# A change to a kernel

A Trainium2 kernel in Tile for eight cores. Each change is traced through the code before it is run; then its result is given, and at the end why.

## The inputs

From the reference program:

~~~python
kernel_name = 'mk_sandwich_d1_jaxref_r8_21e0ab'
~~~

The reference program's inputs, by name, type and shape, before any split over the cores:

~~~text
L0_attn_x: bfloat16 [4, 1024, 128]
L0_attn_Wq: bfloat16 [128, 128]
L0_attn_bq: bfloat16 [128]
L0_attn_Wk: bfloat16 [128, 128]
L0_attn_bk: bfloat16 [128]
L0_attn_Wv: bfloat16 [128, 128]
L0_attn_bv: bfloat16 [128]
L0_attn_Wo: bfloat16 [128, 128]
L0_attn_bo: bfloat16 [128]
L0_ffn_Wq: bfloat16 [128, 128]
L0_ffn_bq: bfloat16 [128]
L0_ffn_Wk: bfloat16 [128, 128]
L0_ffn_bk: bfloat16 [128]
L0_ffn_Wv: bfloat16 [128, 128]
L0_ffn_bv: bfloat16 [128]
L0_ffn_Wo: bfloat16 [128, 128]
L0_ffn_bo: bfloat16 [128]
L0_ffn_ln1_g: bfloat16 [128]
L0_ffn_ln1_b: bfloat16 [128]
L0_ffn_ln2_g: bfloat16 [128]
L0_ffn_ln2_b: bfloat16 [128]
L0_ffn_gate_w: bfloat16 [128, 8]
L0_ffn_gate_b: bfloat16 [8]
L0_ffn_W1: bfloat16 [8, 128, 512]
L0_ffn_b1: bfloat16 [8, 512]
L0_ffn_W2: bfloat16 [8, 512, 128]
L0_ffn_b2: bfloat16 [8, 128]
~~~

## The kernel

This version passes the check below. Parts that the changes do not touch are left out, as marked.

~~~python
import contextlib
import math
import ml_dtypes
import numpy as np
import concourse.bass as bass
from concourse import mybir
F32 = mybir.dt.float32
BF16 = mybir.dt.bfloat16
ALU = mybir.AluOpType
ACTF = mybir.ActivationFunctionType
ET = mybir.EngineType
I32 = mybir.dt.int32
GROUPS = [list(range(8))]
NB = 2
T = 1024
NQ = 256
KT = 8
H = 16
DH = 8
NE = 8
EPS = 1e-5
NEG = -1.0e30
SAFE = 75.0
EXCH = 4.0
SCALE = 1.0 / math.sqrt(DH)
def input_shard_spec():
    return {"L0_attn_x": ("core_a", None, None)}
# ... lines 28 to 75 left out
def kernel(tc, ins, outs):
# ... lines 77 to 79 left out
    A = lambda n: ins["L0_attn_" + n]
# ... lines 81 to 87 left out
    AX = mybir.AxisListType.X
    with contextlib.ExitStack() as es:
        cp = es.enter_context(tc.sbuf_pool(name="const", bufs=1))
        wp = es.enter_context(tc.sbuf_pool(name="work", bufs=2))
        sm = es.enter_context(tc.sbuf_pool(name="small", bufs=4))
        pp = es.enter_context(tc.sbuf_pool(name="probs", bufs=5))
        ps = es.enter_context(tc.psum_pool(name="ps", bufs=3))
        pa = es.enter_context(tc.psum_pool(name="pacc", bufs=1))
        pm = es.enter_context(tc.psum_pool(name="pmisc", bufs=1))
        es.enter_context(tc.manual_schedule())
        done = {("v", "a", 0, 3)}
        class Chain:
            def __init__(self, gen=None, keys=()):
                self.gen, self.keys, self.ct = gen, set(keys), 0.0
        class Clk:
            now = 0.0
            dve = 0.0
            cur = Chain()
            forced = False
        ck = Clk()
        side = []
        def spend(c, dve=False):
            ch = ck.cur
            t = max(ch.ct, ck.now)
            if dve:
                t = max(t, ck.dve)
                ck.dve = t + c
            ch.ct = t + c
        def run(ch):
            prev, ck.cur = ck.cur, ch
            try:
                next(ch.gen)
            except StopIteration:
                side.remove(ch)
            ck.cur = prev
        def step_side():
            for ch in list(side):
                while ch in side and ch.ct <= ck.now + 0.35:
                    run(ch)
        def drain_to(key):
            while key not in done:
                ch = next(c for c in side if key in c.keys)
                ck.forced = True
                run(ch)
                ck.forced = False
                if ck.cur.gen is None:
                    ck.now = max(ck.now, ch.ct)
        class Timed:
            def __init__(self, eng, cost, dve):
                self.eng, self.cost, self.dve = eng, cost, dve
            def __getattr__(self, name):
                fn = getattr(self.eng, name)
                if name in ("partition_id", "snap"):
                    return fn
                def call(*a, **k):
                    ap = k.get("in_", None) if "reduce" in name else k.get("out", None)
                    if ap is None:
                        ap = a[1] if "reduce" in name else a[0]
                    spend(self.cost(name, ap), self.dve)
                    return fn(*a, **k)
                return call
        def vcost(name, ap):
            if name == "bn_stats":
                return 0.21
            if name == "bn_aggr":
                return 0.08
            n = ap.free_size()
            return (66 + (n / 2 if n > 1024 else n)) / 960 + 0.03
        def gcost(name, ap):
            return 0.8 + 0.1 * ap.free_size() if ap.free_size() <= 16 else 0.5 + ap.free_size() * 0.002
        V_, GT = Timed(nc.vector, vcost, True), Timed(nc.gpsimd, gcost, False)
        G_, P_, A_ = nc.gpsimd, nc.tensor, nc.scalar
        def pe(c):
            spend(c + 0.3)
        def S(name="s"):
            return ps.tile([128, 1024], F32, tag="s", name=name)
        def M(name="m"):
            return pm.tile([128, 512], F32, tag="m", name=name)
        def Mb(name="mb"):
            return pm.tile([128, 1024], BF16, tag="m", name=name)
        def newacc():
            return pa.tile([128, 512], F32, tag="acc", name="acc")
        def accv(t):
            return t[:, 0:288].rearrange("p (q h c) -> p q h c", q=2, h=H)
        xt = [cp.tile([128, KT, 128], BF16, name=f"xt{b}") for b in range(NB)]
        def load_x(eng, b, hh):
            eng.dma_start(out=xt[b][:, 4 * hh : 4 * hh + 4, :],
                          in_=x[b, 512 * hh : 512 * hh + 512, :].rearrange("(k p) d -> p k d", p=128))
        warm = cp.tile([128, 8], F32, name="warm")
        zt = cp.tile([128, 512], BF16, name="zt")
        posr = cp.tile([128, T], BF16, name="posr")
        augK = cp.tile([128, 2, 8, 16], BF16, name="augK")
        augQ = cp.tile([128, 2, 8, 16], BF16, name="augQ")
        V_.memset(warm[:], 1.0)
        V_.memset(zt[:], 0.0)
        V_.memset(posr[:], 0.0)
        V_.memset(augK[:], 0.0)
        V_.memset(augQ[:], 0.0)
        brow = {l: cp.tile([1, 2, 8, 16], BF16, name="brow" + l) for l in "af"}
        for l in "af":
            V_.memset(brow[l][:], 0.0)
        A_.activation(out=warm[:, 0:1], in_=warm[:, 1:2], func=ACTF.Sqrt)
        hot = newacc()
        def heat(n):
            for _ in range(n):
                P_.matmul(hot[:, 0:512], lhsT=zt[:, 0:128], rhs=zt[:], start=True, stop=True)
        load_x(nc.sync, 0, 0)
        pid_s = nc.sync.partition_id()
        r_s = nc.sync.snap(pid_s % 4)
        perm = cp.tile([128, 160], BF16, name="perm")
        nc.sync.dma_start(out=perm[:], in_=perm_d[bass.ds(r_s, 1), :, :].rearrange("a p f -> (a p) f"))
        nc.sync.dma_start(out=posr[0:4, :], in_=pos_d[bass.ds(r_s, 1), :, :].rearrange("a p f -> (a p) f"))
        load_x(nc.sync, 0, 1)
        wr = {l + n: cp.tile([128, 128], BF16, name=l + n) for l in "af" for n in ("Wq", "Wk", "Wv", "Wo")}
        cb = cp.tile([128, 768], BF16, name="cb")
        cf = cp.tile([128, 20], F32, name="cf")
        A_.dma_start(out=wr["aWk"][:], in_=A("Wk")[:, :])
        A_.dma_start(out=wr["aWq"][:], in_=A("Wq")[:, :])
        A_.dma_start(out=cf[:], in_=cf_d[:, :])
        A_.dma_start(out=cb[:], in_=cb_d[:, :])
        G_.dma_start(out=augK[0:3, :, :, :].rearrange("p g h s -> p (g h s)"), in_=aug_d[:, :])
        G_.dma_start(out=augK[3:4, :, :, 0:8], in_=A("bk")[:].rearrange("(o g h d) -> o g h d", o=1, g=2, h=8))
        G_.dma_start(out=augQ[3:4, :, :, 0:8], in_=A("bq")[:].rearrange("(o g h d) -> o g h d", o=1, g=2, h=8))
        G_.dma_start(out=brow["a"][:, :, :, 0:8], in_=A("bk")[:].rearrange("(o g h d) -> o g h d", o=1, g=2, h=8))
        G_.dma_start(out=wr["aWv"][:], in_=A("Wv")[:, :])
        pid_v = V_.partition_id()
        g4_v = V_.snap((pid_v // 4) * 4)
        load_x(nc.sync, 1, 0)
        load_x(nc.sync, 1, 1)
        nc.sync.dma_start(out=wr["aWo"][:], in_=A("Wo")[:, :])
        rows = cp.tile([8, 128], BF16, name="rows")
        vecs = [A("bv"), Fi("bq"), Fi("bk"), Fi("bv")]
        for i, v in enumerate(vecs):
            nc.sync.dma_start(out=rows[i : i + 1, :], in_=v[:].unsqueeze(0))
        bcs = {}
        def load_bc(n, v):
            t = cp.tile([128, 128], BF16, name="bc" + n)
            nc.sync.dma_start(out=t[:], in_=v[:].unsqueeze(0).to_broadcast((128, 128)))
            bcs[n] = t
        nc.sync.dma_start(out=brow["f"][:, :, :, 0:8], in_=Fi("bk")[:].rearrange("(o g h d) -> o g h d", o=1, g=2, h=8))
        load_bc("abo", A("bo"))
        xo = [cp.tile([128, 2, 128], BF16, name=f"xo{b}") for b in range(NB)]
# ... lines 230 to 238 left out
        gb = cp.tile([128, NE], BF16, name="gb")
        nc.sync.dma_start(out=gb[:], in_=Fi("gate_b")[:].unsqueeze(0).to_broadcast((128, NE)))
        gw = cp.tile([128, NE], BF16, name="gw")
        nc.sync.dma_start(out=gw[:], in_=Fi("gate_w")[:, :])
        b2 = cp.tile([NE, 128], BF16, name="b2")
        nc.sync.dma_start(out=b2[:], in_=Fi("b2")[:, :])
        b1r = cp.tile([32, 128], BF16, name="b1r")
        nc.sync.dma_start(out=b1r[:], in_=Fi("b1")[:, :].rearrange("e (f p) -> (e f) p", p=128))
        w1 = cp.tile([128, NE, 512], BF16, name="w1")
        nc.sync.dma_start(out=w1[:], in_=Fi("W1")[:, :, :].rearrange("e d f -> d e f"))
        w2 = cp.tile([128, NE, 4, 128], BF16, name="w2")
# ... lines 250 to 252 left out
        wpad = {l + n: cp.tile([128, 2, 8, 16], BF16, name=f"{l}{n}p") for l in "af" for n in ("Wq", "Wk")}
        maskf = cp.tile([128, 8, NQ], BF16, name="maskf")
        mhalf = cp.tile([128, 8], F32, name="mhalf")
        ebase = cp.tile([128, 16], F32, name="ebase")
        Mexp = cp.tile([128, 2, 8, 16], BF16, name="Mexp")
        V = [[cp.tile([128, KT, H, 9], BF16, name=f"V{l}{b}") for b in range(NB)] for l in range(2)]
        Pd = {k: cp.tile([128, H, 128], BF16, name=f"Pd{k}") for k in (1, 2, 3)}
        for n in ("aWk", "aWq"):
            V_.memset(wpad[n][:], 0.0)
        G_.memset(V[0][0][:, :, :, 8:9], 1.0)
        G_.memset(mhalf[:], -0.5)
        G_.memset(ebase[:], math.e)
        quart = cp.tile([128, 2], F32, name="quart")
        G_.memset(quart[:], 0.25)
        ones = cp.tile([128, 1], BF16, name="ones")
        G_.memset(ones[:], 1.0)
        def pad_w(n):
            V_.tensor_copy(wpad[n][:, :, :, 0:8], wr[n][:].rearrange("p (g h d) -> p g h d", g=2, h=8))
        def stats(src, n):
            st = sm.tile([128, 8, 6], F32, tag="st", name="st")
            mv = sm.tile([128, 8, 2], F32, tag="mv", name="mv")
            for i in range(n):
                V_.bn_stats(out=st[:, i, :], in_=src(i))
            for i in range(n):
                V_.bn_aggr(out=mv[:, i, :], in_=st[:, i, :])
            return mv
        def rstd(mv, n, act=False):
            ve = sm.tile([128, 8], F32, tag="ve", name="ve")
            V_.tensor_scalar(out=ve[:, 0:n], in0=mv[:, 0:n, 1], scalar1=EPS, scalar2=None, op0=ALU.add)
            rs = sm.tile([128, 8], F32, tag="rs", name="rs")
            if act:
                sd = sm.tile([128, 8], F32, tag="sd", name="sd")
                A_.activation(out=sd[:, 0:n], in_=ve[:, 0:n], func=ACTF.Sqrt)
                V_.reciprocal(rs[:, 0:n], sd[:, 0:n])
            else:
                GT.tensor_tensor(out=rs[:, 0:n], in0=ve[:, 0:n], in1=mhalf[:, 0:n], op=ALU.pow)
            return rs
        def norm(dst, src, mv, rs, i, eng=None):
            (eng or V_).tensor_scalar(out=dst, in0=src, scalar1=mv[:, i, 0:1], scalar2=rs[:, i : i + 1], op0=ALU.subtract, op1=ALU.mult)
        def bc2(t):
            return t[:].unsqueeze(1).to_broadcast((128, 2, 128))
        def flat(t):
            return t[:].rearrange("p g h s -> p (g h s)")
        class St:
            pass
        def new_state(l, b):
            s = St()
            s.l, s.b = l, b
            s.Kp = wp.tile([128, 2, T], BF16, tag="Kp", name="Kp")
            s.qp = wp.tile([128, 2, NQ], BF16, tag="qp", name="qp")
            s.Qm = wp.tile([128, 2, 8, NQ], BF16, tag="Qm", name="Qm")
            s.V = V["af".index(l)][b]
            return s
        def mm_k(s, dst, g, kT, c0, n, stop_aug=False):
            P_.matmul(dst, lhsT=flat(wpad[s.l + "Wk"])[:, 128 * g : 128 * g + 128], rhs=kT[:, c0 : c0 + n],
                      start=True, stop=s.l == "f", skip_group_check=True)
            if s.l == "a":
                P_.matmul(dst, lhsT=flat(augK)[:, 128 * g : 128 * g + 128], rhs=posr[:, c0 : c0 + n], start=False, stop=True,
                          skip_group_check=True)
        def ev_k(s, eng, src, g, c0, n):
            o = s.Kp[:, g, c0 : c0 + n]
            if s.l == "f":
                V_.tensor_scalar(out=o, in0=src, scalar1=kbf[:, g : g + 1], scalar2=None, op0=ALU.add)
            elif eng is A_:
                A_.activation(out=o, in_=src, func=ACTF.Copy)
            else:
                eng.tensor_copy(o, src)
        def mm_q(s, dst, g, qT, c0, n, first):
            P_.matmul(dst, lhsT=flat(wpad[s.l + "Wq"])[:, 128 * g : 128 * g + 128], rhs=qT, start=first, stop=s.l == "f",
                      skip_group_check=True)
            if s.l == "a":
                P_.matmul(dst, lhsT=flat(augQ)[:, 128 * g : 128 * g + 128], rhs=posr[:, 0:n], start=False, stop=True,
                          skip_group_check=True)
        def ev_q(s, src, g, c0, n):
            b = cf[:, g : g + 1] if s.l == "a" else qbf[:, g : g + 1]
            V_.tensor_scalar(out=s.qp[:, g, c0 : c0 + n], in0=src, scalar1=SCALE, scalar2=b, op0=ALU.mult, op1=ALU.add)
        def mask_q(s, g, c0, n, eng=None):
            (eng or V_).tensor_tensor(out=s.Qm[:, g, :, c0 : c0 + n], in0=s.qp[:, g, c0 : c0 + n].unsqueeze(1).to_broadcast((128, 8, n)),
                                      in1=maskf[:, :, c0 : c0 + n], op=ALU.mult)
        def mm_v(s, dst, kT, kts):
            for i, kt in enumerate(kts):
                P_.matmul(dst[:, 128 * i : 128 * i + 128], lhsT=kT[:, 128 * kt : 128 * kt + 128], rhs=wr[s.l + "Wv"][:],
                          start=(i % 4 == 0), stop=True, skip_group_check=True)
        def ev_v(s, src, kts):
            n = len(kts)
            V_.tensor_copy(s.V[:, kts[0] : kts[0] + n, :, 0:8], src[:, 0 : 128 * n].rearrange("p (k h d) -> p k h d", k=n, h=H))
        kbm = {}
        def kbound(l):
            wk, br = flat(wpad[l + "Wk"]), brow[l][:].rearrange("p g h s -> p (g h s)")
            V_.tensor_scalar(out=br, in0=br, scalar1=1.0 / math.sqrt(128.0), scalar2=None, op0=ALU.mult)
            yield
            gp = M("gram")
            for g in range(2):
                c = slice(128 * g, 128 * g + 128)
                P_.matmul(gp[:, c], lhsT=wk[:, c], rhs=wk[:, c], start=g == 0, stop=False, skip_group_check=True)
                P_.matmul(gp[:, c], lhsT=br[:, c], rhs=br[:, c], start=False, stop=True, skip_group_check=True)
            pe(0.3)
            gm = wp.tile([128, 2, 128], BF16, tag="gm", name="gm")
            V_.tensor_tensor(out=gm[:], in0=gp[:, 0:256].rearrange("p (g c) -> p g c", g=2),
                             in1=cb[:, 640:768].unsqueeze(1).to_broadcast((128, 2, 128)), op=ALU.mult)
            yield
            hp = M("gram2")
            for g in range(2):
                P_.matmul(hp[:, 128 * g : 128 * g + 128], lhsT=gm[:, g, :], rhs=gm[:, g, :], start=g == 0, stop=True,
                          skip_group_check=True)
            pe(0.15)
            hc = wp.tile([128, 2, 128], F32, tag="hc", name="hc")
            hs = wp.tile([128, 2, 128], F32, tag="hs", name="hs")
            V_.tensor_copy(hc[:], hp[:, 0:256].rearrange("p (g c) -> p g c", g=2))
            V_.tensor_tensor(out=hs[:], in0=hc[:], in1=hc[:], op=ALU.mult)
            r = sm.tile([128, 2], F32, tag="r", name="r")
            V_.reduce_sum(r[:], hs[:], axis=AX)
            rb = sm.tile([128, 2], BF16, tag="rb", name="rb")
            V_.tensor_scalar(out=rb[:], in0=r[:], scalar1=1.0e30, scalar2=None, op0=ALU.min)
            yield
            tp = M("trace")
            P_.matmul(tp[:, 0:2], lhsT=cb[:, 640:768], rhs=rb[:], start=True, stop=True)
            pe(0.05)
            tr = sm.tile([128, 2], F32, tag="tr", name="tr")
            V_.tensor_copy(tr[:], tp[:, 0:2])
            pw = sm.tile([128, 2], F32, tag="pw", name="pw")
            GT.tensor_tensor(out=pw[:], in0=tr[:], in1=quart[:], op=ALU.pow)
            kbm[l] = cp.tile([128, 2, 8], BF16, name="kbm" + l)
            yield
            for g in range(2):
                V_.tensor_scalar(out=kbm[l][:, g, :], in0=cf[:, 11:19], scalar1=pw[:, g : g + 1], scalar2=256.0 * 1.1,
                                 op0=ALU.mult, op1=ALU.mult)
            done.add(("kb", l))
        def flag(s, c0, nq, between=None):
            drain_to(("kb", s.l))
            sq = wp.tile([128, 2, NQ], BF16, tag="sq", name="sq")
            V_.tensor_tensor(out=sq[:, :, 0:nq], in0=s.qp[:, :, c0 : c0 + nq], in1=s.qp[:, :, c0 : c0 + nq], op=ALU.mult)
            yield
            bp = M("bp")
            n = 0
            for g in range(2):
                for q in range(nq // 128):
                    P_.matmul(bp[:, 8 * n : 8 * n + 8], lhsT=sq[:, g, 128 * q : 128 * q + 128], rhs=kbm[s.l][:, g, :],
                              start=n == 0, stop=True, skip_group_check=True)
                    n += 1
            pe(0.1)
            if between:
                between()
            bm = sm.tile([128, 1], F32, tag="bm", name="bm")
            V_.reduce_max(bm[:], bp[:, 0 : 8 * n], axis=AX)
            bf = sm.tile([128, 1], BF16, tag="bf", name="bf")
            V_.tensor_scalar(out=bf[:], in0=bm[:], scalar1=SAFE * SAFE, scalar2=None, op0=ALU.is_gt)
            spend(0.1)
            yield
            cp_ = M("cnt")
            P_.matmul(cp_[0:1, 0:1], lhsT=bf[:], rhs=ones[:], start=True, stop=True)
            pe(0.05)
            s.fl = sm.tile([1, 1], I32, tag="fl", name="fl")
            V_.tensor_scalar(out=s.fl[:], in0=cp_[0:1, 0:1], scalar1=0.5, scalar2=None, op0=ALU.is_gt)
            spend(0.1)
        spec = [None]
        def branch(s, qts, nk, key):
            yield
            ahead = spec[0](key) if spec[0] and ck.forced else []
            rv = nc.values_load(s.fl[0:1, 0:1], engines=(ET.PE, ET.DVE),
                                skip_runtime_bounds_check_because="the flag is the result of a comparison")
            cur, ck.cur = ck.cur, Chain()
            keep = ck.dve
            with tc.If(rv > 0, preferred_fallthrough_block=False):
# ... lines 417 to 423 left out
            spend(0.6)
            done.add(key)
        def true_max(s, qt, nk):
            qs = slice(128 * qt, 128 * qt + 128)
            mx = sm.tile([128, 2, H], F32, tag="mx", name="mx")
            neg = None
            if s.l == "a":
                neg = wp.tile([128, T], F32, tag="neg", name="neg")
                pq = M("pq")
                po = wp.tile([128, 4, 32], BF16, tag="po", name="po")
                V_.tensor_copy(po[:], posr[:].rearrange("p (k c) -> p k c", c=128)[:, 4 * qt : 4 * qt + 4, 0:32])
                P_.matmul(pq[:, 0:1], lhsT=po[:].rearrange("p k c -> p (k c)"),
                          rhs=cb[:, 512:513], start=True, stop=True)
                pqs = sm.tile([128, 1], F32, tag="pqs", name="pqs")
                V_.tensor_copy(pqs[:], pq[:, 0:1])
                for c in range(nk // 512):
                    pk = M("pk")
                    P_.matmul(pk[:], lhsT=cb[:, 512:640], rhs=posr[:, 512 * c : 512 * c + 512], start=True, stop=True)
                    V_.tensor_scalar(out=neg[:, 512 * c : 512 * c + 512], in0=pk[:], scalar1=pqs[:, 0:1], scalar2=NEG,
                                     op0=ALU.is_gt, op1=ALU.mult)
            for h in range(H):
                for c in range(nk // 512):
# ... lines 446 to 449 left out
                    if s.l == "a":
                        sb = wp.tile([128, 512], F32, tag="scs", name="scs")
                        V_.tensor_tensor(out=sb[:], in0=sc[:], in1=neg[:, 512 * c : 512 * c + 512], op=ALU.add)
                        src = sb[:]
                    V_.reduce_max(mx[:, c, h : h + 1], src, axis=AX)
            for c in range(1, nk // 512):
                V_.tensor_tensor(out=mx[:, 0, :], in0=mx[:, 0, :], in1=mx[:, c, :], op=ALU.max)
            V_.tensor_scalar(out=Mexp[:, :, :, 14], in0=mx[:, 0, :].rearrange("p (g h) -> p g h", g=2), scalar1=-1.0,
                             scalar2=None, op0=ALU.mult)
            for g in range(2):
                mt = M("mt")
                P_.matmul(mt[:, 0:128], lhsT=flat(Mexp)[:, 128 * g : 128 * g + 128], rhs=ident, start=True, stop=True)
                V_.tensor_tensor(out=s.qp[:, g, qs], in0=s.qp[:, g, qs], in1=mt[:, 0:128], op=ALU.add)
        def transp_x(xn, tp):
            for i in range(4):
                P_.transpose(tp[:, 128 * i : 128 * i + 128], xn[:, i, :], perm[:, 0:128])
        def drain(gen):
            for _ in gen:
                pass
        def own(xT, hh, n):
            return xT[:].rearrange("p (k c) -> p k c", c=128)[:, 4 * hh : 4 * hh + n, 0:32]
        def act(eng_cost, **k):
            A_.activation(**k)
            ck.now += eng_cost
        st = {}
        s0 = st["a", 0] = new_state("a", 0)
        for n in ("aWk", "aWq"):
            pad_w(n)
        V_.tensor_copy(maskf[:, :, 0:128], cf[:, 3:11].unsqueeze(2).to_broadcast((128, 8, 128)))
        xT0 = wp.tile([128, T], BF16, tag="xT", name="xT")
        xn0 = [wp.tile([128, 4, 128], BF16, tag="xn", name="xn") for _ in range(2)]
        heat(8)
        kb = kbound("a")
        next(kb)
        next(kb)
        heat(7)
        mv0 = stats(lambda i: xt[0][:, i, :], 4)
        ve0 = sm.tile([128, 8], F32, tag="ve", name="ve")
        V_.tensor_scalar(out=ve0[:, 0:4], in0=mv0[:, 0:4, 1], scalar1=EPS, scalar2=None, op0=ALU.add)
        sd0 = sm.tile([128, 8], F32, tag="sd", name="sd")
        A_.activation(out=sd0[:, 0:4], in_=ve0[:, 0:4], func=ACTF.Sqrt)
        rs0 = sm.tile([128, 8], F32, tag="rs", name="rs")
        V_.reciprocal(rs0[:, 0:4], sd0[:, 0:4])
        A_.activation(out=warm[:, 2:3], in_=warm[:, 1:2], func=ACTF.Exp)
        for i in range(4):
            norm(xn0[0][:, i, :], xt[0][:, i, :], mv0, rs0, i)
        tp0 = Mb("tp")
        transp_x(xn0[0], tp0)
        A_.activation(out=xT0[:, 0:512], in_=tp0[:, 0:512], func=ACTF.Copy)
        next(kb)
        next(kb)
        qps = newacc()
        for g in range(2):
            mm_q(s0, qps[:, 128 * g : 128 * g + 128], g, own(xT0, 0, 4), 0, 128, g == 0)
        kps = [S("kps"), S("kps")]
        for g in range(2):
            mm_k(s0, kps[g][:, 0:512], g, xT0[:], 0, 512)
        for g in range(2):
            A_.activation(out=s0.qp[:, g, 0:128], in_=qps[:, 128 * g : 128 * g + 128], func=ACTF.Identity,
                          bias=cf[:, g : g + 1], scale=SCALE)
        for g in range(2):
            ev_k(s0, A_, kps[g][:, 0:512], g, 0, 512)
        vps = S("vps")
        mm_v(s0, vps, xT0, range(0, 4))
        mv1 = stats(lambda i: xt[0][:, 4 + i, :], 4)
        rs1 = rstd(mv1, 4)
        drain(kb)
        fl0 = flag(s0, 0, 128, lambda: mask_q(s0, 0, 0, 128))
        next(fl0)
        next(fl0)
        mask_q(s0, 1, 0, 128)
        drain(fl0)
        V_.tensor_copy(s0.V[:, 0:4, :, 0:8], vps[:, 0:512].rearrange("p (k h d) -> p k h d", k=4, h=H))
        for i in range(4):
            norm(xn0[1][:, i, :], xt[0][:, 4 + i, :], mv1, rs1, i)
        for k in (1, 2, 3):
            G_.memset(Pd[k][:, :, 0 : 32 * k], 0.0)
        G_.memset(V[0][1][:, :, :, 8:9], 1.0)
        G_.memset(Mexp[:], 0.0)
        def prep1_second():
            s, xT = s0, xT0
            yield
            tp = Mb("tp")
            transp_x(xn0[1], tp)
            pe(0.3)
            V_.tensor_copy(xT[:, 512:1024], tp[:, 0:512])
            V_.tensor_copy(maskf[:, :, 128:256], cf[:, 3:11].unsqueeze(2).to_broadcast((128, 8, 128)))
            ck.cur.ct -= 0.6
            yield
            qps = M("qps")
            for g in range(2):
                mm_q(s, qps[:, 128 * g : 128 * g + 128], g, own(xT, 1, 4), 128, 128, g == 0)
            pe(0.2)
            for g in (0, 1):
                ev_q(s, qps[:, 128 * g : 128 * g + 128], g, 128, 128)
            kps = S("kps")
            for g in range(2):
                mm_k(s, kps[:, 512 * g : 512 * g + 512], g, xT[:], 512, 512)
            for g in range(2):
                act(0.48, out=s.Kp[:, g, 512:1024], in_=kps[:, 512 * g : 512 * g + 512], func=ACTF.Copy)
            def both():
                for g in (0, 1):
                    mask_q(s, g, 128, 128)
            yield from flag(s, 128, 128, both)
            yield from branch(s, [1], T, ("a", 0, 1))
            yield from v_side(s, xT, range(4, 8))
        def k_side(s, kT):
            for g in range(2):
                yield
                kps = S("kps")
                for c in range(2):
                    mm_k(s, kps[:, 512 * c : 512 * c + 512], g, kT[:], 512 * c, 512)
                pe(0.9 if s.l == "a" else 0.5)
                o = s.Kp[:, g, :]
                if ck.forced and g == 1:
                    b = 0.0 if s.l == "a" else kbf[:, 1:2]
                    act(1.1, out=o, in_=kps[:], func=ACTF.Copy if s.l == "a" else ACTF.Identity, bias=b)
                else:
                    ev_k(s, V_, kps[:], g, 0, 1024)
                    if g == 0:
                        ck.cur.ct -= 1.1
        def q_side(s, qT):
            yield
            qps = M("qps")
            for g in range(2):
                mm_q(s, qps[:, NQ * g : NQ * g + NQ], g, qT, 0, NQ, g == 0)
            pe(0.3)
            for g in (0, 1):
                ev_q(s, qps[:, NQ * g : NQ * g + NQ], g, 0, NQ)
            def both():
                for g in (0, 1):
                    mask_q(s, g, 0, NQ)
            yield from flag(s, 0, NQ, both)
        def v_side(s, kT, kts):
            n = len(kts)
            yield
            vps = S("vps")
            mm_v(s, vps, kT, kts)
            pe(0.5)
            ev_v(s, vps, kts)
            done.add(("v", s.l, s.b, kts[-1]))
        def prep1(b):
            s = st["a", b] = new_state("a", b)
            xT = wp.tile([128, T], BF16, tag="xT", name="xT")
            xns, ms = [], []
            for hh in range(2):
                yield
                mv = stats(lambda i: xt[b][:, 4 * hh + i, :], 4)
                ms.append((mv, rstd(mv, 4)))
            for hh in range(2):
                yield
                xn = wp.tile([128, 4, 128], BF16, tag="xn", name="xn")
                for i in range(4):
                    norm(xn[:, i, :], xt[b][:, 4 * hh + i, :], *ms[hh], i)
                xns.append(xn)
            yield
            tp = Mb("tp")
            for hh in range(2):
                transp_x(xns[hh], tp[:, 512 * hh : 512 * hh + 512])
            pe(0.5)
            V_.tensor_copy(xT[:], tp[:])
            yield from q_side(s, own(xT, 0, 8))
            yield from k_side(s, xT)
            yield from branch(s, [0, 1], T, ("a", b))
            yield from v_side(s, xT, range(0, 8))
        qbf = cp.tile([128, 2], F32, name="qbf")
        kbf = cp.tile([128, 2], F32, name="kbf")
        b1c = cp.tile([128, 32], F32, name="b1c")
        cols = cp.tile([128, 8], BF16, name="cols")
        bo_bc = {}
        def consts():
            for n in ("fWk", "fWq"):
                V_.memset(wpad[n][:], 0.0)
                pad_w(n)
            for b in range(NB):
                G_.memset(V[1][b][:, :, :, 8:9], 1.0)
            tb = Mb("tb")
            P_.transpose(tb[:, 0:8], rows[:], ident[0:8, 0:8])
            pe(0.1)
            V_.tensor_copy(cols[:, 0:4], tb[:, 0:4])
            yield
            bp = M("bpc")
            for g in range(2):
                P_.matmul(bp[:, 8 * g : 8 * g + 4], lhsT=cb[:, 128 + 128 * g : 256 + 128 * g], rhs=cols[:, 0:4],
                          start=(g == 0), stop=True, skip_group_check=True)
            pe(0.1)
            bpv = bp[:, 0:16].rearrange("p (g v) -> p g v", g=2)
            V_.tensor_scalar(out=qbf[:], in0=bpv[:, :, 1], scalar1=SCALE, scalar2=None, op0=ALU.mult)
            V_.tensor_scalar(out=kbf[:], in0=bpv[:, :, 2], scalar1=cf[:, 2:3], scalar2=None, op0=ALU.add)
            for li, l in enumerate("af"):
                bvb = cp.tile([128, 128], BF16, name="bvb" + l)
                V_.tensor_copy(bvb[:], cols[:, 3 * li : 3 * li + 1].to_broadcast((128, 128)))
                yield
                bps = M("bps")
                P_.matmul(bps[:, 0:128], lhsT=bvb[:], rhs=wr[l + "Wo"][:], start=True, stop=True)
                pe(0.1)
                t = cp.tile([128, 128], F32, name="bo_bc" + l)
                V_.tensor_tensor(out=t[:], in0=bps[:, 0:128], in1=bcs[l + "bo"][:], op=ALU.add)
                bo_bc[l] = t
                yield
            done.add("consts")
            yield from kbound("f")
            yield
            tb = Mb("tb2")
            P_.transpose(tb[:, 0:32], b1r[:], ident[0:32, 0:32])
            pe(0.1)
            V_.tensor_copy(b1c[:], tb[:, 0:32])
        x1 = [cp.tile([128, 2, 128], F32, name=f"x1{b}") for b in range(NB)]
        y0 = [cp.tile([128, 2, 128], F32, name=f"y0{b}") for b in range(NB)]
        y0T = [cp.tile([128, NQ], BF16, name=f"y0T{b}") for b in range(NB)]
        yall = [cp.tile([128, 8, NQ], BF16, name=f"yall{b}") for b in range(NB)]
        ysel = [cp.tile([128, 4, NQ], BF16, name=f"ysel{b}") for b in range(NB)]
        accs = {}
        heads = {}
        def post_head(key):
            acc = accs[key]
            rden = sm.tile([128, 2, H], F32, tag="rden", name="rden")
            V_.reciprocal(rden[:], acc[:, :, :, 8])
            O = heads[key] = wp.tile([128, 2, H, 8], BF16, tag="O", name="O")
            V_.tensor_tensor(out=O[:], in0=acc[:, :, :, 0:8], in1=rden[:].unsqueeze(3).to_broadcast((128, 2, H, 8)), op=ALU.mult)
        def post(l, b, dst):
            O = heads[l, b]
# ... lines 672 to 676 left out
            OT = wp.tile([128, 256], BF16, tag="OT", name="OT")
# ... lines 678 to 686 left out
        def to_T(yb, dst):
            yield
            tp = Mb("tp")
            for q in range(2):
                P_.transpose(tp[:, 128 * q : 128 * q + 128], yb[:, q, :], ident)
            pe(0.15)
            V_.tensor_copy(dst, tp[:, 0:256])
        def mid(b):
            a = wp.tile([128, 2, 128], F32, tag="a", name="a")
# ... lines 696 to 705 left out
            yb = wp.tile([128, 2, 128], BF16, tag="yb", name="yb")
# ... lines 707 to 725 left out
        h_ = [cp.tile([128, 2, 128], F32, name=f"h{b}") for b in range(NB)]
        hT = cp.tile([128, 2 * NQ], BF16, name="hT")
        cw = [cp.tile([128, 2, NE], F32, name=f"cw{b}") for b in range(NB)]
        zacc = [cp.tile([128, 2, 128], F32, name=f"z{b}") for b in range(NB)]
        def mid2(b):
            a = wp.tile([128, 2, 128], F32, tag="a", name="a2")
# ... lines 732 to 737 left out
            hb = wp.tile([128, 2, 128], BF16, tag="yb", name="hb")
# ... lines 739 to 752 left out
            lg = sm.tile([128, 2, NE], F32, tag="lg", name="lg")
            V_.tensor_tensor(out=lg[:], in0=gp[:, 0:16].rearrange("p (q e) -> p q e", q=2),
                             in1=gb[:].unsqueeze(1).to_broadcast((128, 2, NE)), op=ALU.add)
            top = sm.tile([128, 2, 8], F32, tag="top", name="top")
            ex = sm.tile([128, 2, NE], F32, tag="ex", name="ex")
# ... lines 758 to 760 left out
            ee = sm.tile([128, 2, NE], F32, tag="ee", name="ee")
            GT.tensor_tensor(out=ee[:].rearrange("p q e -> p (q e)"), in0=ebase[:], in1=ex[:].rearrange("p q e -> p (q e)"),
                             op=ALU.pow)
            sel = sm.tile([128, 2, NE], F32, tag="sel", name="sel")
            V_.tensor_tensor(out=sel[:], in0=lg[:], in1=top[:, :, 1:2].to_broadcast((128, 2, NE)), op=ALU.is_ge)
            den = sm.tile([128, 2], F32, tag="den", name="den")
# ... lines 767 to 770 left out
            cwb = sm.tile([128, 2, NE], BF16, tag="cwb", name="cwb")
# ... lines 772 to 777 left out
            cT = sm.tile([8, 256], BF16, tag="cT", name="cT")
# ... lines 779 to 788 left out
        fin = [cp.tile([128, 2, 128], BF16, name=f"fin{b}") for b in range(NB)]
        fall = [cp.tile([128, 2, 8, 128], BF16, name=f"fall{b}") for b in range(NB)]
        def final(b):
            a = wp.tile([128, 2, 128], F32, tag="a", name="za")
# ... lines 793 to 815 left out
        def pv(s, acc, Pap, kt, q, h, first):
            P_.matmul(acc[:, q, h, :], lhsT=Pap, rhs=s.V[:, kt, h, :], start=first, stop=True, skip_group_check=True)
        def get_acc(key):
            if key not in accs:
                accs[key] = accv(newacc())
                return True
            return False
        def units1(b):
            key = ("a", b)
            for q in range(2):
                for kt in range(4 * q + 4):
                    k = max(0, kt - 4 * q)
                    lo = 32 * k
                    hs = 8 if k <= 1 else 16
                    for h0 in range(0, H, hs):
                        yield unit1(key, q, kt, k, lo, hs, h0, kt >= 4 * q)
        def unit1(key, q, kt, k, lo, hs, h0, diag):
# ... lines 833 to 836 left out
            def qk(redo=False):
# ... lines 838 to 842 left out
                for i in range(hs):
                    h = h0 + i
                    g = h // 8
                    P_.matmul(u.sv[:, i, c0 : c0 + m], lhsT=s.Kp[:, g, 128 * kt : 128 * kt + 128],
                              rhs=s.Qm[:, g, h % 8, 128 * q + lo : 128 * q + 128],
                              start=(i % nb == 0), stop=True, skip_group_check=True)
                if diag:
                    for i in range(0, hs, nb):
                        n = min(nb, hs - i)
                        P_.matmul(u.sv[:, i : i + n, c0 : c0 + 32], lhsT=ident, rhs=negm.unsqueeze(1).to_broadcast((128, n, 32)),
                                  start=False, stop=True, skip_group_check=True)
            def exp():
                u.P = pp.tile([128, 8, 128], BF16, tag="P", name="P")[:] if k == 0 else Pd[k][:, h0 : h0 + hs, :]
                A_.activation(out=u.P[:, :, lo:128], in_=u.sv[:, :, c0 : c0 + m], func=ACTF.Exp)
            def dopv():
                drain_to(("v", "a", key[1], 7 if key[1] == 1 or kt >= 4 else 3))
                first = get_acc(key)
                for i in range(hs):
                    pv(st[key], accs[key], u.P[:, i, :], kt, q, h0 + i, first and i == 0)
            u.qk, u.exp, u.pv = qk, exp, dopv
            u.w = (hs * m + 61) / 1200.0
            u.need = key if key[1] == 1 or q == 0 else ("a", 0, 1)
            return u
        def units2(b):
            for kt in range(KT):
                for h0 in range(0, H, 4):
                    yield unit2(("f", b), kt, h0)
        def unit2(key, kt, h0):
            u = St()
            def qk(redo=False):
                s = st[key]
                if not redo:
                    u.s = S()
                u.sv = u.s[:].rearrange("p (h c) -> p h c", c=NQ)
                for i in range(4):
                    h = h0 + i
                    P_.matmul(u.sv[:, i, :], lhsT=s.Kp[:, h // 8, 128 * kt : 128 * kt + 128], rhs=s.Qm[:, h // 8, h % 8, :],
                              start=(i % 2 == 0), stop=True, skip_group_check=True)
            def exp():
                u.P = pp.tile([128, 4, NQ], BF16, tag="P", name="P2")
                A_.activation(out=u.P[:], in_=u.sv, func=ACTF.Exp)
            def dopv():
                drain_to(("v", "f", key[1], 7))
                first = get_acc(key)
                for i in range(4):
                    for q in range(2):
                        pv(st[key], accs[key], u.P[:, i, 128 * q : 128 * q + 128], kt, q, h0 + i, first and i == 0 and q == 0)
            u.qk, u.exp, u.pv = qk, exp, dopv
            u.w = 0.905
# ... lines 892 to 894 left out
        def units_moe(e, t0, n, need):
            nf = 1024 // n
            box = St()
            for f0 in range(0, 4, nf):
                yield unit_moe(e, t0, n, f0, nf, box, need)
        def unit_moe(e, t0, n, f0, nf, box, need):
            u = St()
            nt = n // 128
            def qk(redo=False):
                u.s = S()
                u.sv = u.s[:].rearrange("p (f c) -> p f c", c=n)
                for i in range(nf):
                    f = f0 + i
                    P_.matmul(u.sv[:, i, :], lhsT=w1[:, e, 128 * f : 128 * f + 128], rhs=hT[:, t0 : t0 + n],
                              start=(i * n % 512 == 0), stop=True, skip_group_check=True)
            def exp():
                u.g1 = pp.tile([128, nf, n], BF16, tag="P", name="g1")
                for i in range(nf):
                    f = f0 + i
                    A_.activation(out=u.g1[:, i, :], in_=u.sv[:, i, :], func=ACTF.Gelu, bias=b1c[:, 4 * e + f : 4 * e + f + 1])
            def dopv():
                if f0 == 0:
                    nyp[0] ^= ("z", 1) in done
                    box.yp = M("yp") if nyp[0] else newacc()
                for t in range(nt):
                    for i in range(nf):
                        P_.matmul(box.yp[:, 128 * t : 128 * t + 128], lhsT=u.g1[:, i, 128 * t : 128 * t + 128],
                                  rhs=w2[:, e, f0 + i, :], start=(t == 0 and f0 + i == 0), stop=(f0 + i == 3), skip_group_check=True)
                if f0 + nf == 4:
                    for b in range(t0 // NQ, (t0 + n + NQ - 1) // NQ):
                        drain_to(("z", b))
                    for t in range(nt):
                        tt = t0 // 128 + t
                        z = zacc[tt // 2][:, tt % 2, :]
                        V_.scalar_tensor_tensor(out=z, in0=box.yp[:, 128 * t : 128 * t + 128], scalar=cw[tt // 2][:, tt % 2, e : e + 1],
                                                in1=z, op0=ALU.mult, op1=ALU.add)
            u.qk, u.exp, u.pv = qk, exp, dopv
            u.w = 1.43 if nf == 4 else 1.15
            u.need = ("h", t0 + n > NQ)
            return u
        units = []
        hooks = {}
        def add(us):
            units.extend(us)
            return len(units) - 1
# ... lines 940 to 949 left out
        def after(i):
            if i == e0:
                post_head(("a", 0))
                return [Chain(mid(0), [("f", 0), ("v", "f", 0, 7)])]
            if i == e1:
                post_head(("a", 1))
                return [Chain(mid(1), [("f", 1), ("v", "f", 1, 7)])]
            if i == e2:
                post_head(("f", 0))
                return [Chain(mid2(0), [("h", False), ("z", 0)])]
            if i == e3:
                post_head(("f", 1))
                return [Chain(mid2(1), [("h", True), ("z", 1)])]
            if i == e4:
                return [Chain(final(0))]
            return []
        done.add(("a", 0))
        LOOK = 2
        n = len(units)
        pos = [0, 0]
        def ahead(key):
            us = []
            while pos[0] - pos[1] < 3 and pos[0] < n and units[pos[0]].need == key and len(us) < 2:
                us.append(units[pos[0]])
                units[pos[0]].qk()
                pos[0] += 1
            return us
        spec[0] = ahead
        ck.forced = True
        drain(branch(s0, [0], 512, ("a", 0)))
        ck.forced = False
        ck.now = ck.dve = 0.0
        side.append(Chain(prep1_second(), [("a", 0, 1), ("v", "a", 0, 7)]))
        side.append(Chain(prep1(1), [("a", 1), ("v", "a", 1, 7)]))
        side.append(Chain(consts(), ["consts", ("kb", "f")]))
        for i in range(-LOOK, n + 1):
            while pos[0] < n and pos[0] <= i + LOOK:
                drain_to(units[pos[0]].need)
                if pos[0] <= i + LOOK:
                    units[pos[0]].qk()
                    pos[0] += 1
            if 0 <= i < n:
                units[i].exp()
                pos[1] = i + 1
            if 0 <= i - 1 < n:
                units[i - 1].pv()
                for ch in after(i - 1):
                    ch.ct = ck.dve
                    side.append(ch)
            if 0 <= i < n:
                ck.now += units[i].w
                step_side()
        A_.activation(out=warm[:, 4:5], in_=warm[:, 1:2], func=ACTF.Sqrt)
        for ch in list(side):
            while ch in side:
                run(ch)
        drain(final(1))
~~~

## The check

Each version is built for the chip and then run in the instruction-level simulator with its race detector on. The run must end, and the outputs must be finite and agree with the reference within bounds. A version can fail by a data race, a semaphore race, a deadlock, NaN or inf, wrong values, a read of memory that it has not written, or a refusal by the build. The simulator fills memory that was never written with NaN and refuses most reads of bytes that still belong to an earlier tile. Tile gives a tile its slot at its first write; tiles of one tag take their slots in the order in which the code first writes them, while other ready work may be reordered; a deadlock over slots is found when the kernel is built.

## Change 1, to the kernel above

~~~diff
--- before.py
+++ after.py
@@ -179,18 +179,18 @@
         augK = cp.tile([128, 2, 8, 16], BF16, name="augK")
         augQ = cp.tile([128, 2, 8, 16], BF16, name="augQ")
         V_.memset(warm[:], 1.0)
+        brow = {l: cp.tile([1, 2, 8, 16], BF16, name="brow" + l) for l in "af"}
         V_.memset(zt[:], 0.0)
-        V_.memset(posr[:], 0.0)
+        V_.memset(brow["a"][:], 0.0)
         V_.memset(augK[:], 0.0)
         V_.memset(augQ[:], 0.0)
-        brow = {l: cp.tile([1, 2, 8, 16], BF16, name="brow" + l) for l in "af"}
-        for l in "af":
-            V_.memset(brow[l][:], 0.0)
+        V_.memset(posr[:], 0.0)
+        V_.memset(brow["f"][:], 0.0)
         A_.activation(out=warm[:, 0:1], in_=warm[:, 1:2], func=ACTF.Sqrt)
         hot = newacc()
         def heat(n):
             for _ in range(n):
-                P_.matmul(hot[:, 0:512], lhsT=zt[:, 0:128], rhs=zt[:], start=True, stop=True)
+                P_.matmul(hot[:, 256:512], lhsT=zt[:, 0:128], rhs=zt[:, 0:256], start=True, stop=True, skip_group_check=True)
         load_x(nc.sync, 0, 0)
         pid_s = nc.sync.partition_id()
         r_s = nc.sync.snap(pid_s % 4)
@@ -205,10 +205,10 @@
         A_.dma_start(out=wr["aWq"][:], in_=A("Wq")[:, :])
         A_.dma_start(out=cf[:], in_=cf_d[:, :])
         A_.dma_start(out=cb[:], in_=cb_d[:, :])
+        G_.dma_start(out=brow["a"][:, :, :, 0:8], in_=A("bk")[:].rearrange("(o g h d) -> o g h d", o=1, g=2, h=8))
         G_.dma_start(out=augK[0:3, :, :, :].rearrange("p g h s -> p (g h s)"), in_=aug_d[:, :])
         G_.dma_start(out=augK[3:4, :, :, 0:8], in_=A("bk")[:].rearrange("(o g h d) -> o g h d", o=1, g=2, h=8))
         G_.dma_start(out=augQ[3:4, :, :, 0:8], in_=A("bq")[:].rearrange("(o g h d) -> o g h d", o=1, g=2, h=8))
-        G_.dma_start(out=brow["a"][:, :, :, 0:8], in_=A("bk")[:].rearrange("(o g h d) -> o g h d", o=1, g=2, h=8))
         G_.dma_start(out=wr["aWv"][:], in_=A("Wv")[:, :])
         pid_v = V_.partition_id()
         g4_v = V_.snap((pid_v // 4) * 4)
@@ -341,7 +341,7 @@
             wk, br = flat(wpad[l + "Wk"]), brow[l][:].rearrange("p g h s -> p (g h s)")
             V_.tensor_scalar(out=br, in0=br, scalar1=1.0 / math.sqrt(128.0), scalar2=None, op0=ALU.mult)
             yield
-            gp = M("gram")
+            gp = hp = S("gram") if l == "a" else M("gram")
             for g in range(2):
                 c = slice(128 * g, 128 * g + 128)
                 P_.matmul(gp[:, c], lhsT=wk[:, c], rhs=wk[:, c], start=g == 0, stop=False, skip_group_check=True)
@@ -351,21 +351,24 @@
             V_.tensor_tensor(out=gm[:], in0=gp[:, 0:256].rearrange("p (g c) -> p g c", g=2),
                              in1=cb[:, 640:768].unsqueeze(1).to_broadcast((128, 2, 128)), op=ALU.mult)
             yield
-            hp = M("gram2")
             for g in range(2):
                 P_.matmul(hp[:, 128 * g : 128 * g + 128], lhsT=gm[:, g, :], rhs=gm[:, g, :], start=g == 0, stop=True,
                           skip_group_check=True)
             pe(0.15)
-            hc = wp.tile([128, 2, 128], F32, tag="hc", name="hc")
+            r = sm.tile([128, 2], F32, tag="r", name="r")
             hs = wp.tile([128, 2, 128], F32, tag="hs", name="hs")
-            V_.tensor_copy(hc[:], hp[:, 0:256].rearrange("p (g c) -> p g c", g=2))
-            V_.tensor_tensor(out=hs[:], in0=hc[:], in1=hc[:], op=ALU.mult)
-            r = sm.tile([128, 2], F32, tag="r", name="r")
-            V_.reduce_sum(r[:], hs[:], axis=AX)
+            if l == "a":
+                for g in range(2):
+                    A_.activation(out=hs[:, g, :], in_=hp[:, 128 * g : 128 * g + 128], func=ACTF.Square, accum_out=r[:, g : g + 1])
+            else:
+                hc = wp.tile([128, 2, 128], F32, tag="hc", name="hc")
+                V_.tensor_copy(hc[:], hp[:, 0:256].rearrange("p (g c) -> p g c", g=2))
+                V_.tensor_tensor(out=hs[:], in0=hc[:], in1=hc[:], op=ALU.mult)
+                V_.reduce_sum(r[:], hs[:], axis=AX)
             rb = sm.tile([128, 2], BF16, tag="rb", name="rb")
             V_.tensor_scalar(out=rb[:], in0=r[:], scalar1=1.0e30, scalar2=None, op0=ALU.min)
             yield
-            tp = M("trace")
+            tp = hp
             P_.matmul(tp[:, 0:2], lhsT=cb[:, 640:768], rhs=rb[:], start=True, stop=True)
             pe(0.05)
             tr = sm.tile([128, 2], F32, tag="tr", name="tr")
@@ -478,27 +481,26 @@
         V_.tensor_copy(maskf[:, :, 0:128], cf[:, 3:11].unsqueeze(2).to_broadcast((128, 8, 128)))
         xT0 = wp.tile([128, T], BF16, tag="xT", name="xT")
         xn0 = [wp.tile([128, 4, 128], BF16, tag="xn", name="xn") for _ in range(2)]
-        heat(8)
-        kb = kbound("a")
-        next(kb)
-        next(kb)
-        heat(7)
+        heat(22)
         mv0 = stats(lambda i: xt[0][:, i, :], 4)
         ve0 = sm.tile([128, 8], F32, tag="ve", name="ve")
         V_.tensor_scalar(out=ve0[:, 0:4], in0=mv0[:, 0:4, 1], scalar1=EPS, scalar2=None, op0=ALU.add)
         sd0 = sm.tile([128, 8], F32, tag="sd", name="sd")
         A_.activation(out=sd0[:, 0:4], in_=ve0[:, 0:4], func=ACTF.Sqrt)
+        kb = kbound("a")
+        next(kb)
         rs0 = sm.tile([128, 8], F32, tag="rs", name="rs")
         V_.reciprocal(rs0[:, 0:4], sd0[:, 0:4])
         A_.activation(out=warm[:, 2:3], in_=warm[:, 1:2], func=ACTF.Exp)
         for i in range(4):
             norm(xn0[0][:, i, :], xt[0][:, i, :], mv0, rs0, i)
+        next(kb)
         tp0 = Mb("tp")
         transp_x(xn0[0], tp0)
         A_.activation(out=xT0[:, 0:512], in_=tp0[:, 0:512], func=ACTF.Copy)
         next(kb)
-        next(kb)
-        qps = newacc()
+        heat(4)
+        qps = hot
         for g in range(2):
             mm_q(s0, qps[:, 128 * g : 128 * g + 128], g, own(xT0, 0, 4), 0, 128, g == 0)
         kps = [S("kps"), S("kps")]
@@ -507,19 +509,21 @@
         for g in range(2):
             A_.activation(out=s0.qp[:, g, 0:128], in_=qps[:, 128 * g : 128 * g + 128], func=ACTF.Identity,
                           bias=cf[:, g : g + 1], scale=SCALE)
+        next(kb)
         for g in range(2):
             ev_k(s0, A_, kps[g][:, 0:512], g, 0, 512)
-        vps = S("vps")
+        vps = M("vps")
         mm_v(s0, vps, xT0, range(0, 4))
+        V_.tensor_copy(s0.V[:, 0:4, :, 0:8], vps[:, 0:512].rearrange("p (k h d) -> p k h d", k=4, h=H))
+        heat(4)
         mv1 = stats(lambda i: xt[0][:, 4 + i, :], 4)
-        rs1 = rstd(mv1, 4)
         drain(kb)
         fl0 = flag(s0, 0, 128, lambda: mask_q(s0, 0, 0, 128))
         next(fl0)
         next(fl0)
         mask_q(s0, 1, 0, 128)
         drain(fl0)
-        V_.tensor_copy(s0.V[:, 0:4, :, 0:8], vps[:, 0:512].rearrange("p (k h d) -> p k h d", k=4, h=H))
+        rs1 = rstd(mv1, 4)
         for i in range(4):
             norm(xn0[1][:, i, :], xt[0][:, 4 + i, :], mv1, rs1, i)
         for k in (1, 2, 3):
@@ -981,7 +985,7 @@
         ck.now = ck.dve = 0.0
         side.append(Chain(prep1_second(), [("a", 0, 1), ("v", "a", 0, 7)]))
         side.append(Chain(prep1(1), [("a", 1), ("v", "a", 1, 7)]))
-        side.append(Chain(consts(), ["consts", ("kb", "f")]))
+        late = [Chain(consts(), ["consts", ("kb", "f")])]
         for i in range(-LOOK, n + 1):
             while pos[0] < n and pos[0] <= i + LOOK:
                 drain_to(units[pos[0]].need)
@@ -998,6 +1002,8 @@
                     side.append(ch)
             if 0 <= i < n:
                 ck.now += units[i].w
+                if late and ("a", 0, 1) in done:
+                    side.append(late.pop())
                 step_side()
         A_.activation(out=warm[:, 4:5], in_=warm[:, 1:2], func=ACTF.Sqrt)
         for ch in list(side):
~~~

### Trace

1. The diff in order.
   - The memsets of `brow["a"]` and `posr` move.
   - `heat` shrinks to `hot[:, 256:512]`.
   - The `brow["a"]` DMA moves to the front of the `G_` queue.
   - `kbound` takes one PSUM tile for gram, gram2 and trace: tag "s" for l="a", tag "m" for l="f". For "a", the square-sum goes to `A_.activation(... accum_out=...)`.
   - The prologue reorders `next(kb)`, adds `heat(4)` twice, and sets `qps = hot`.
   - `vps` moves to tag "m" with an earlier copy, and `rs1` is made later.
   - `consts()` joins `side` only after ("a",0,1) is done.

2. Memsets and DMA. `brow` is created before its memset, and both keys are cleared before their DMAs. `zt` is written before heat reads columns 0:256. Every DMA into `brow`, `posr` or `augK` still follows its memset in the code, so Tile's tracking orders each pair. This closes.

3. Does heat harm the queries that share `hot`? Heat's `start=True` clears written-bits over the whole bank, as the Trainium skill's PSUM page states. Heat(22) and the first heat(4) precede `mm_q`. There g=0 starts, its aug matmul adds, g=1 finds clear bits and overwrites, and its aug adds. The second heat(4) comes after both groups are complete and writes only columns 256:512. It clears bits, not data, and `qps` is not accumulated further. The ACT reads of columns 0:256 share the bank, but Tile serializes accesses by two engines to one bank of a tile. Values and order hold.

4. Is one tile sound for the three products of `kbound`?
   - Gram, g=0: start, then add `br`. g=1: overwrite, then add.
   - Gram2 starts at g=0 on the same bank after `gm` has read it. g=1 has no start, but its bits are clear, so it overwrites.
   - Trace starts on columns 0:2 after the squares have read gram2.
   
   These are write-after-read edges on one tile. The arithmetic agrees with the old three-tile form.

5. Is the Square legal? ACT may read fp32 PSUM and write SBUF `hs`. The two accumulator outputs fill `r[:,0]` and `r[:,1]` before `rb` reads both. Square is listed among the activation functions. Table loads are placed by the compiler. This closes.

6. Prologue slots. Tag "s" has three slots: gram takes one, the two `kps` take the others. Gram's last read is `tr`, in the fourth `next(kb)`, whose PE matmul follows `mm_k` without needing a fourth slot. Tag "m" has one slot: `tp0` is read by the ACT copy, then `vps` by its V copy, then `bp` and `cnt` follow. Each release is issued before the next first write. `hot` is last written by the second heat(4), before `get_acc` asks for the acc slot. No cycle here.

7. `rs1` later: `mv1` exists, and the norm of `xn0[1]` still follows `rs1`. `hot` in heat has no reader in 256:512. Closed.

8. Now l="f". `gp = hp = S("gram") if l == "a" else M("gram")` takes the single "m" slot (`pmisc`, bufs=1). The `yield` after `gm`, and the one after `rb`, fall while the tile still has accesses to come. Formerly each M tile in `kbound` was read for the last time before the next yield. Can another chain first write an "m" tile inside this gap? If so, its PE write waits for gram's release, while the matmuls leading to that release stand later in PE's order under `manual_schedule`.

9. Does `step_side` leave the chain there? Its loop needs `ch.ct <= ck.now + 0.35`. The gram segment spends `pe(0.3)`, which is 0.6, and a 256-wide V operation, (66+256)/960+0.03 = 0.37. So ct is at least now+0.97 and the loop leaves the chain. The next segment spends 0.45 on PE and over 1.1 on V, and leaves again. The slot is thus held over several units unless a forced drain runs the chain through.

10. Timing by hand, taking units of batch 0 then batch 1 and `m` as 128-lo. (The ordering lines 940–949 and the `branch` If body are left out.)
    - First trip, i=0: now=0.90, and `prep1_second` and `prep1(1)` start.
    - i=4: unit 6 needs ("a",0,1), so it is forced; now becomes about 9.6, and `consts` joins.
    - `consts` spends i=4 to 17 on its transposes and bias products, each M tile read before its yield. At about i=17 it scales `br` and yields.
    - i=18: unit 20 needs ("a",1). `prep1(1)` is forced through `cnt`, `k_side` and branch, so its M uses end before gram. Now is about 28.1, then 29.0 after the unit.
    - The same `step_side` runs gram: ct about 31.3, slot held.

11. Does `prep1(1)` collide then? By this count no: only `v_side` remains, which uses S. But i=20 issues pv of unit 19, the last of batch 0's twenty, and `after` appends `Chain(mid(0), ...)` with ct=`ck.dve`, about 31.8. At i=21, now is about 31.3: `consts` runs gram2, moving its ct to about 33.0. At i=22, now is about 32.0: the limit, about 32.3, admits `mid(0)` but not `consts`. So `mid(0)` runs between gram2 and trace.

12. What does `mid(0)` write first? Its body and `post` are left out. `post` has to turn `O` into `OT`, which needs a PE transpose into PSUM; the printed `to_T`, `transp_x` callers and `consts` all use M for such work. The pacc slot is held by a running accumulator, and S serves the score units. Whether the unseen segment is the first M writer is not shown. A slightly earlier gram would instead meet `prep1(1)`'s visible `qps`, `bp` or `cnt` on the same tag.

13. If an "m" write falls there, PE stands at it waiting for the gram tile's release. The release needs `tr` on V, which needs the trace matmul behind that write on PE. This is a slot cycle, which the build finds. A forced `drain_to(("kb","f"))` inside `flag` helps only if nothing took M earlier.

14. Weighing. The prologue changes close by lines. The fault that stands out is the l="f" `M("gram")` held across two yields on a one-slot tag, with `mid(0)` computed to run in the gap. Its certainty rests on left-out lines. The forecast is a deadlock over the "m" slot at build time; if no M write falls in the gap, the version would pass.

Verdict before the run: it deadlocks (chance of passing: 24 in 100).

### Result

The version deadlocked.

~~~text
concourse.bass_interp.DeadlockException: Deadlock detected!
Tile tp_1839 (needed by I-1840, InstMatmult from kernel.py::679) is waiting for a slot of tag 'm' of pool 'pmisc' (bufs=1); all of that tag's slots are held by gram_1710.
If the tiles on a line above must be live at the same time, raise bufs= for their tag or give some of them another tag.
Core 0, ins I-1841, InstMatmult from kernel.py::679 deadlocked waiting for instruction I-1840, InstMatmult from kernel.py::679 to start in instruction I-1841
Core 0, ins I-1843, InstTensorCopy from kernel.py::147 deadlocked waiting for instruction I-1841, InstMatmult from kernel.py::679 to complete in instruction I-1843
Core 0, ins I-1843, InstTensorCopy from kernel.py::147 deadlocked waiting for instruction I-1840, InstMatmult from kernel.py::679 to complete in instruction I-1843
Core 0, ins I-1845, InstMatmult from kernel.py::850 deadlocked waiting for instruction I-1841, InstMatmult from kernel.py::679 to start in instruction I-1845
Core 0, ins I-1846, InstMatmult from kernel.py::850 deadlocked waiting for instruction I-1845, InstMatmult from kernel.py::850 to start in instruction I-1846
Core 0, ins I-1847, InstMatmult from kernel.py::850 deadlocked waiting for instruction I-1846, InstMatmult from kernel.py::850 to start in instruction I-1847
Core 0, ins I-1848, InstMatmult from kernel.py::850 deadlocked waiting for instruction I-1847, InstMatmult from /opt
~~~

## Trying a fix

Step 8 found this fault, step 13 its cycle: gram_1710 is the l="f" tile holding tag 'm' of 'pmisc' (bufs=1). Writer tp_1839 (I-1840, kernel.py::679) is likely step 12's left-out transpose in post. Separate M tiles for "f", each read before its yield, break the hold.

~~~diff
--- before.py
+++ after.py
@@ -342,5 +342,5 @@
             V_.tensor_scalar(out=br, in0=br, scalar1=1.0 / math.sqrt(128.0), scalar2=None, op0=ALU.mult)
             yield
-            gp = hp = S("gram") if l == "a" else M("gram")
+            gp = S("gram") if l == "a" else M("gram")
             for g in range(2):
                 c = slice(128 * g, 128 * g + 128)
@@ -352,4 +352,5 @@
                              in1=cb[:, 640:768].unsqueeze(1).to_broadcast((128, 2, 128)), op=ALU.mult)
             yield
+            hp = gp if l == "a" else M("gram2")
             for g in range(2):
                 P_.matmul(hp[:, 128 * g : 128 * g + 128], lhsT=gm[:, g, :], rhs=gm[:, g, :], start=g == 0, stop=True,
@@ -369,5 +370,5 @@
             V_.tensor_scalar(out=rb[:], in0=r[:], scalar1=1.0e30, scalar2=None, op0=ALU.min)
             yield
-            tp = hp
+            tp = hp if l == "a" else M("trace")
             P_.matmul(tp[:, 0:2], lhsT=cb[:, 640:768], rhs=rb[:], start=True, stop=True)
             pe(0.05)
~~~

For "f", gm, hc and tr each read their tile before the chain yields, so no other chain can meet a held "m" slot. The "a" path keeps its one "s" tile beside the two kps tiles, three slots in all, released at tr before the first score tiles. No space is added. What remains is a second fault that the deadlock hid, in the late consts chain, in the shared hot bank or in left-out lines; none shows in the printed code. Chance of passing: 88 in 100.

The patched version passed the check.

The run confirms that separate "m" tiles for l="f" end the deadlock, and the check finds no second fault. The patched version was not run on a chip. The patch cures the fault. It gives up the merged tile for "f" and keeps it for "a". The try guessed that the writer is in left-out lines of `post`, and the pass does not test that. `bufs=2` on `pmisc` is no alternative: the printed pools already fill all eight PSUM banks.

## Why change 1 failed

The rule is that PE issues in code order under `manual_schedule`, so nothing that the release of a one-slot tile needs may stand on PE behind another tile's first write of that tag. Issuing the tile's last access before any other chain can make that write is enough to keep to this. Before the change `M("gram")`, `M("gram2")` and `M("trace")` were each read for the last time ahead of the next `yield`. The change moves later lines down by four (the score matmul of `unit1`, 846 as printed, is 850 in the message), which puts the blocked transpose at line 675, among the left-out lines 672 to 676 of `post`.

On a chip. The build stops while the instructions are being ordered, so no program exists and nothing reaches a chip.

The trace in hindsight. Step 8 decided it, with the cycle of step 13: one "m" tile held across yields on a one-slot tag. Step 11's timing led to `mid(0)`, and the result is consistent with it, though the message does not name the chain.

Step 6's count for "a" holds: gram and two `kps` are three "s" tiles, and `vps` went to "m". The patched version keeps that part and passes.

Step 12 rested on left-out lines and left the first "m" writer open. The message settles that it is a PE instruction on a tile `tp`, and the line count places it in `post`.

To carry over. When separate tiles of a one-slot tag are merged into one inside a generator, check whether the merged tile now lives across a yield at which another chain may first write that tag on the same in-order engine.
